# A change to a kernel

A Trainium2 kernel in raw Bass. Each change is traced through the code before it is run; then its result is given, and at the end why.

## The inputs

From the reference program:

~~~python
kernel_name = 'mk_decoder_preln_d1_seqx_r2_f0b5b6'
~~~

The reference program's inputs, by name, type and shape:

~~~text
x: float32 [2, 2048, 512]
ctx_1024: float32 [2, 77, 512]
L0_attn_W_q: float32 [512, 512]
L0_attn_W_k: float32 [512, 512]
L0_attn_W_v: float32 [512, 512]
L0_attn_W_o: float32 [512, 512]
L0_ffn_weights: float32 [512, 512]
L0_ffn_scale: float32 [512]
L0_ffn_bias: float32 [512]
~~~

## The kernel

This version passes the check below. Parts that the changes do not touch are left out, as marked.

~~~python
from contextlib import ExitStack
import numpy as np
import concourse.bass as bass
from concourse import mybir
F32 = mybir.dt.float32
F16 = mybir.dt.float16
ALU = mybir.AluOpType
ACT = mybir.ActivationFunctionType
AX_X = mybir.AxisListType.X
P = 128
B, S, D = 2, 2048, 512
H = 16
DK = D // H
T = 77
NTOK = B * S
CH = D // P
BLK = 512
TB = BLK // P
NBLK = NTOK // BLK
WS = 64.0
EPS = 1e-5
CLIP = 100.0
SM_SCALE = 1.0 / float(np.sqrt(np.float32(DK)))
KT = S // P
UQ = 1024
NU = B * H * S // UQ
NSTEP = NU * KT
SR = 3 * DK
MR = SR
AHEAD = 24
NP = 8
POOL_TILES = (0, 1, 3, 4, 6, 7, 9, 10, 12, 13)
UH = S // UQ
QT = UQ // P
KB = S // 512
HS = UH * KT
ITER = 2 * HS
UNITS = ITER // KT
QB = UQ // 4
TBLK = 256
def after(eng, sem, count):
    if isinstance(count, int) and count <= 0:
        return
    eng.wait_ge(sem, count)
def apart(eng, passed, *waits):
    for sem, c in waits:
        after(eng, sem, c)
    eng.sem_inc(passed)
def decoder_layer(nc, x, ctx_in, wq, wk, wv, wo, wf, fscale, fbias, ident_in, cos_in, sin_in, out):
    r_scr = nc.dram_tensor("r_scr", (2, UQ), F32, kind="Internal").ap()
    q_scr = nc.dram_tensor("q_scr", (B, 2, D, S), F16, kind="Internal").ap()
    k_scr = nc.dram_tensor("k_scr", (B, 2, D, S), F16, kind="Internal").ap()
    att_scr = nc.dram_tensor("att_scr", (D, NTOK), F32, kind="Internal").ap()
# ... lines 54 to 56 left out
    with ExitStack() as top:
        def sb(name, shape, dt, st=top):
            return st.enter_context(nc.sbuf_tensor(name, shape, dt))
        def sem(name, st=top):
            return st.enter_context(nc.semaphore(name))
        ps = top.enter_context(nc.psum_tensor("ps", [P, 8, 512], F32))
        ident = sb("ident", [P, P], F32)
        v_all = sb("v_all", [P, B * H, KT, DK], F32)
        mxs = Maxima(sb, sem, ps, ident, q_scr, k_scr, top)
        project(nc, sb, sem, ps, ident, v_all, mxs, x_t, (wq, wk, wv), ident_in, cos_in, sin_in, q_scr, k_scr)
        wT = {"wo": sb("woT", [P, 2, CH, D], F16)}
        wfT = sb("wfT", [P, CH, D], F16)
        ctxT = sb("ctxT", [P, B, 2, CH, T], F16)
        ctxr = sb("ctxr", [T, B, 2, D], F16)
        fsc = sb("fsc", [P, D], F32)
        fbi = sb("fbi", [P, D], F32)
        late = LateWeights(sb, sem, ps, wT, wfT, ctxT, ctxr, ident, fsc, fbi, ctx_in, wo, wf, fscale, fbias, top)
        nrm = Normaliser(sb, sem, r_scr, att_scr, top)
        inputs = TailInputs(sb, sem, x_s, att_scr, top)
        attend(nc, sb, sem, ps, v_all, mxs, nrm, late, inputs.first)
        tail(nc, sb, sem, ps, wT, wfT, ctxT, ctxr, ident, fsc, fbi, inputs, nrm, out_s)
class Weights:
    BANKS = (2, 3, 4, 5, 6, 7)
    def __init__(self, sb, sem, ps, ident, raw, dram, st):
        self.T = [sb(f"w{m}T", [P, 2, CH, D], F16, st) for m in "qkv"]
        self.ps, self.ident, self.raw, self.dram = ps, ident, raw, dram
        self.w_in = [sem(f"w_in{i}", st) for i in range(3)]
        self.turned = sem("w_turned", st)
        self.hi_done = sem("w_hi", st)
        self.lo_done = sem("w_lo", st)
# ... lines 87 to 90 left out
    def src(self, m, c):
        return self.in_order(m, self.ps[:, self.bank(m, c), :], "p (r e) -> p e r")
    def bank(self, m, c):
        return self.BANKS[(CH * m + c) % len(self.BANKS)]
    def load(self, sp, m):
        sp.dma_start(self.raw[m], self.dram[m].rearrange("(o p) i -> p o i", p=P)).then_inc(self.w_in[m], 16)
    def turn(self, pe, m):
        pe.wait_ge(self.w_in[m], 16)
        for c in range(CH):
            j = CH * m + c
            after(pe, self.hi_done, j - len(self.BANKS) + 1)
            after(pe, self.lo_done, j - len(self.BANKS) + 1)
            for o in range(CH):
                ins = pe.transpose(self.ps[:, self.bank(m, c), o * P:(o + 1) * P], self.raw[m][:, o, c * P:(c + 1) * P],
                                   self.ident[:, :])
            ins.then_inc(self.turned, 1)
    def high(self, act, m):
        for c in range(CH):
            act.wait_ge(self.turned, CH * m + c + 1)
            act.activation(self.dst(m, c, 0), self.src(m, c), ACT.Copy, scale=WS).then_inc(self.hi_done, 1)
    def low(self, dve, m):
        for c in range(CH):
            dve.wait_ge(self.hi_done, CH * m + c + 1)
            dve.scalar_tensor_tensor(self.dst(m, c, 1), self.src(m, c), WS, self.dst(m, c, 0), ALU.mult, ALU.subtract)\
                .then_inc(self.lo_done, 1)
class LateWeights:
    def __init__(self, sb, sem, ps, wT, wfT, ctxT, ctxr, ident, fsc, fbi, ctx_in, wo, wf, fscale, fbias, st):
        self.ps, self.wT, self.wfT, self.ctxT, self.ctxr, self.ident = ps, wT, wfT, ctxT, ctxr, ident
        self.fsc, self.fbi = fsc, fbi
        self.ctx_in, self.w_dram, self.fscale, self.fbias = ctx_in, (wo, wf), fscale, fbias
        self.sb, self.st = sb, st
        self.w_in = [sem(f"late_w_in{i}", st) for i in range(2)]
        self.c_in, self.sc_in = sem("c_in", st), sem("sc_in", st)
        self.signed = sem("signed", st)
        self.turned = sem("late_turned", st)
        self.hi_done, self.lo_done = sem("late_hi", st), sem("late_lo", st)
        self.c_hi = sem("c_hi", st)
        self.jobs = [("wo", c) for c in range(CH)] + [("ctx", b) for b in range(B)] + [("wf", c) for c in range(CH)]
        self.banks = Maxima.BANKS
    def buffers(self, st):
        self.wraw = self.sb("late_wraw", [P, 2, CH, D], F32, st)
        self.craw = self.sb("craw", [T, B, D], F32, st)
    def bank(self, j):
        return self.banks[j % len(self.banks)]
    def dst(self, j, half):
# ... lines 136 to 141 left out
    def src(self, j):
        bank = self.ps[:, self.bank(j), :]
        return bank.rearrange("p (c t) -> p c t", c=CH)[:, :, 0:T] if self.jobs[j][0] == "ctx" else bank
    def load(self, sp):
        for i, w in enumerate(self.w_dram):
            sp.dma_start(self.wraw[:, i, :, :], w.rearrange("(o p) i -> p o i", p=P)).then_inc(self.w_in[i], 16)
        sp.dma_start(self.craw[:, :, :], self.ctx_in.rearrange("b t d -> t b d")).then_inc(self.c_in, 16)
        for t, w in ((self.fsc, self.fscale), (self.fbi, self.fbias)):
            sp.dma_start(t[:, :], w.rearrange("(a d) -> a d", a=1).broadcast_to([P, D])).then_inc(self.sc_in, 16)
    def turn(self, pe, j):
# ... lines 152 to 158 left out
        last = j - len(self.banks)
        after(pe, self.hi_done, last + 1)
        after(pe, self.lo_done, min(last, CH + B - 1) + 1)
        for o in range(CH):
            if m == "ctx":
                ins = pe.transpose(self.ps[:, self.bank(j), o * P:o * P + T], self.craw[:, c, o * P:(o + 1) * P], self.ident[0:T, 0:T])
            else:
                ins = pe.transpose(self.ps[:, self.bank(j), o * P:(o + 1) * P],
                                   self.wraw[:, 0 if m == "wo" else 1, o, c * P:(c + 1) * P], self.ident[:, :])
        ins.then_inc(self.turned, 1)
    def high(self, act, j):
        act.wait_ge(self.turned, j + 1)
        act.activation(self.dst(j, 0), self.src(j), ACT.Copy, scale=1.0 if self.jobs[j][0] == "wf" else WS).then_inc(self.hi_done, 1)
    def low(self, dve, j):
        if self.jobs[j][0] != "wf":
            dve.wait_ge(self.hi_done, j + 1)
            dve.scalar_tensor_tensor(self.dst(j, 1), self.src(j), WS, self.dst(j, 0), ALU.mult, ALU.subtract).then_inc(self.lo_done, 1)
    def ctx_high(self, act):
        act.wait_ge(self.c_in, 16)
# ... lines 178 to 187 left out
def project(nc, sb, sem, ps, ident, v_all, mxs, x_t, w_dram, ident_in, cos_in, sin_in, q_scr, k_scr):
    NT = 2 * CH
    with ExitStack() as st:
# ... lines 191 to 202 left out
        EC, OS, OC, ES = range(4)
# ... lines 204 to 236 left out
        TILES = NT + TB
        REST = range(TILES, AHEAD // 2 + 2)
# ... lines 239 to 244 left out
        with nc.Block() as block:
            @block.sync
            def _(sp):
                sp.dma_start(ident[:, :], ident_in).then_inc(id_in, 16)
                wt.load(sp, 0)
                sp.dma_start(xin[:, 0, :, :], x_t[0, 0]).then_inc(x_in[0], 16)
                wt.load(sp, 1)
                sp.dma_start(xin[:, 1, :, :], x_t[1, 0]).then_inc(x_in[1], 16)
                wt.load(sp, 2)
                sp.dma_start(cos[:, :], cos_in).then_inc(tab_in, 16)
                sp.dma_start(sin[:, :], sin_in).then_inc(tab_in, 16)
                def body(i, b):
                    n = 2 * i + b
                    for o in range(NT):
                        g = NT * n + o
                        m, c0 = columns(o)
                        scr = (q_scr, k_scr)[m]
                        for half, ok in ((0, phi), (1, plo)):
                            sp.wait_ge(ok, g + 1)
                            sp.dma_start(scr[b, half, c0:c0 + P, bass.ds(i * BLK, BLK)],
                                         pair[:, o % 2, half, :]).then_inc(stored[o % 2], 16)
                def load(i, b):
                    n = 2 * i + b
                    sp.wait_ge(normed, TB * (n - 1))
                    sp.dma_start(xin[:, b, :, :], x_t[b, i]).then_inc(x_in[b], 16)
                with sp.Fori(0, NBLK // 2 - 1) as i:
                    for b in range(B):
                        load(i + 1, b)
                        body(i, b)
                body(NBLK // 2 - 1, 0)
                for o in range(2):
                    sp.wait_ge(stored[o], 16 * NT * (NBLK - 1))
                mxs.load(sp, 0, 0, 0)
                mxs.load(sp, 0, 0, 1)
                body(NBLK // 2 - 1, 1)
                mxs.store_max(sp, (0, 0))
                sp.wait_ge(mxs.m_in[0], 16)
                for o in range(2):
                    sp.wait_ge(stored[o], 16 * NT * NBLK)
# ... lines 284 to 311 left out
                def low(i, b):
                    n = 2 * i + b
                    for c in range(CH):
                        dve.wait_ge(xhi, CH * n + c + 1)
                        dve.tensor_tensor(xT[:, b, 1, c, :], ps[:, c % 2, :], xT[:, b, 0, c, :], ALU.subtract).then_inc(xlo, 1)
# ... lines 317 to 447 left out
            def _(act):
                def root(i, b):
                    n = 2 * i + b
                    act.wait_ge(var_ok, n + 1)
                    act.activation(std[:, :], var[:, :], ACT.Sqrt).then_inc(std_ok, 1)
                def high(i, b):
                    n = 2 * i + b
                    after(act, vps, TB * (n - 1))
                    for c in range(CH):
                        act.wait_ge(turned, CH * n + c + 1)
                        act.activation(xT[:, b, 0, c, :], ps[:, c % 2, :], ACT.Copy).then_inc(xhi, 1)
                def split(g, o):
                    act.wait_ge(ro_ok, g + 1)
                    if not (isinstance(g, int) and g < 2):
                        act.wait_ge(stored[o % 2], 16 * (g - o % 2))
                    act.activation(pair[:, o % 2, 0, :], prod[:, o // 2 % 2, (EC, OC)[o % 2], :], ACT.Copy).then_inc(phi, 1)
                def evacuate(i, b, following, last=False):
                    n = 2 * i + b
                    for o in range(NT):
                        g = NT * n + o
                        act.wait_ge(proj, g + 1)
                        after(act, prod_ok, 3 * (NT // 2 * n + o // 2 - 1))
                        after(act, ec_ok, NT // 2 * n + o // 2 - 1)
                        act.activation(raw[:, o % 4, :], ps[:, 2 + o % 2, :], ACT.Copy, scale=1.0 / WS).then_inc(raw_ok, 1)
                        if o >= 2:
                            split(g - 2, o - 2)
                        if o == 6 and following:
                            root(*following)
                    for t in range(TB):
                        act.wait_ge(vps, TB * n + t + 1)
                        act.activation(v_all[:, b * H:(b + 1) * H, i * TB + t, :],
                                       ps[:, v_bank(t, last), :].rearrange("p (h d) -> p h d", h=H), ACT.Copy, scale=1.0 / WS).then_inc(v_ok, 1)
                        if t < 2:
                            split(NT * (n + 1) - 2 + t, NT - 2 + t)
                wt.high(act, 0)
                root(0, 0)
                high(0, 0)
                wt.high(act, 1)
                root(0, 1)
                high(0, 1)
                wt.high(act, 2)
                evacuate(0, 0, (1, 0))
                def two(i, last):
                    high(i, 0)
                    evacuate(i - 1, 1, (i, 1))
                    high(i, 1)
                    evacuate(i, 0, None if last else (i + 1, 0))
                with act.Fori(1, NBLK // 2 - 1) as i:
                    two(i, False)
                two(NBLK // 2 - 1, True)
                evacuate(NBLK // 2 - 1, 1, None, True)
            @block.gpsimd
            def _(pool):
                pool.memset(mxs.ks[MR:MR + 1, :, :], 1.0).then_inc(mxs.row_ok, 1)
                pool.wait_ge(mxs.row_ok, 1)
                pool.wait_ge(tab_in, 32)
                def body(i, b):
                    n = 2 * i + b
                    for o in range(0, NT, 2):
                        g, q = NT * n + o, NT // 2 * n + o // 2
                        even, odd = raw[:, o % 4, :], raw[:, o % 4 + 1, :]
                        apart(pool, pool_passed, (raw_ok, g + 1), (ro_ok, g - 2))
                        pool.tensor_tensor(prod[:, o // 2 % 2, ES, :], even, sin[:, bass.ds(i * BLK, BLK)], ALU.mult).then_inc(prod_ok, 1)
                        apart(pool, pool_passed, (raw_ok, g + 2), (phi, g - 2), (plo, g - 2))
                        pool.tensor_tensor(prod[:, o // 2 % 2, OS, :], odd, sin[:, bass.ds(i * BLK, BLK)], ALU.mult).then_inc(prod_ok, 1)
                        pool.tensor_tensor(prod[:, o // 2 % 2, OC, :], odd, cos[:, bass.ds(i * BLK, BLK)], ALU.mult).then_inc(prod_ok, 1)
                loop(pool, body)
def head_of(s):
    return (s // HS) % 2
def exists(it, s):
    return not (isinstance(it, int) and ITER * it + s >= NSTEP)
class Maxima:
    BANKS = (4, 5, 7)
    TURN_AT = 4
    def __init__(self, sb, sem, ps, ident, q_scr, k_scr, st):
        self.ps, self.ident, self.q_scr, self.k_scr = ps, ident, q_scr, k_scr
        self.qs = sb("qs", [MR + 1, 2, S], F16, st)
        self.ks = sb("ks", [MR + 1, 2, S], F16, st)
        self.rmax = sb("rmax", [P, QT, KB], F32, st)
        self.m8 = sb("m8", [P, QT], F32, st)
        self.mrow = sb("mrow", [QT, P], F16, st)
        self.row_ok = sem("row_ok", st)
        self.qk_in = [sem(f"qk_in{i}", st) for i in range(2)]
        self.mx = sem("mx", st)
        self.md = sem("md", st)
        self.m_all = sem("m_all", st)
        self.m_t = sem("m_t", st)
        self.m_r = sem("m_r", st)
        self.m_in = [sem(f"m_in{i}", st) for i in range(2)]
    def bank(self, i):
        return self.BANKS[(i + (i >= self.TURN_AT)) % 3]
    def load(self, sp, b, i, par):
        EH = DK // 2
        for scr, stack, halves in ((self.q_scr, self.qs, (0, 1, 0)), (self.k_scr, self.ks, (0, 0, 1))):
            for r, half in enumerate(halves):
                for e in range(2):
                    r0 = r * DK + e * EH
                    sp.dma_start(stack[r0:r0 + EH, par, :], scr[b, half, bass.ds(e * (D // 2) + (2 * i + par) * EH, EH), :])\
                        .then_inc(self.qk_in[par], 16)
    def store_max(self, sp, v):
        it, w = v
        u = 4 * it + w
        par, uh = w // UH, w % UH
        sp.wait_ge(self.m_r, u + 1)
        sp.dma_start(self.qs[MR:MR + 1, par, uh * UQ:(uh + 1) * UQ], self.mrow[:, :]).then_inc(self.m_in[par], 16)
    def scores(self, pe, it, s, j):
        if not exists(it, s):
            return
        par, uh, k = head_of(s), (s // KT) % UH, s % KT
        if s % HS == 0 and j == 0:
            pe.wait_ge(self.qk_in[par], 192 * (it + 1 + (0 if s < ITER else 1)))
        idx = 2 * k + j
        qt, kb = idx // KB, idx % KB
        u = UNITS * it + s // KT
        if idx == self.TURN_AT + 2:
            after(pe, self.m_r, u)
        if idx in (self.TURN_AT, self.TURN_AT + 1):
            after(pe, self.md, 2 * KT * u + idx - 1)
        else:
            after(pe, self.md, 2 * KT * u + idx - 2)
        q0 = uh * UQ + qt * P
        pe.matmul(self.ps[:, self.bank(idx), :], self.qs[0:SR, par, q0:q0 + P], self.ks[0:SR, par, kb * 512:(kb + 1) * 512],
                  start=True, stop=True).then_inc(self.mx, 1)
    def turn_max(self, pe, it, s):
        if s % KT != self.TURN_AT // 2 - 1:
            return
        v = 4 * it + s // KT
        if isinstance(v, int) and (v == 0 or v > NU):
            return
        pe.wait_ge(self.m_all, v)
        after(pe, self.md, 2 * KT * v + (self.TURN_AT - 2 if exists(it, s) else 0))
        pe.transpose(self.ps[0:QT, self.BANKS[self.TURN_AT % 3], 0:P], self.m8[:, :], self.ident[:, :]).then_inc(self.m_t, 1)
    def reduce(self, dve, it, s, j):
        if not exists(it, s):
            return
        a = ITER * it + s
        u = 4 * it + s // KT
        idx = 2 * (s % KT) + j
        if idx == 0:
            after(dve, self.m_all, u)
        dve.wait_ge(self.mx, 2 * a + j + 1)
        dve.tensor_reduce(self.rmax[:, idx // KB, idx % KB:idx % KB + 1], self.ps[:, self.bank(idx), :], AX_X, ALU.max).then_inc(self.md, 1)
        if idx == 2 * KT - 1:
            dve.wait_ge(self.md, 2 * a + 2)
            after(dve, self.m_t, u)
            dve.tensor_reduce(self.m8[:, :], self.rmax[:, :, :], AX_X, ALU.max).then_inc(self.m_all, 1)
    def negate(self, dve, it, s):
        if s % KT != self.TURN_AT // 2 - 1:
            return
        v = 4 * it + s // KT
        if isinstance(v, int) and (v == 0 or v > NU):
            return
        dve.wait_ge(self.m_t, v)
        q = s // KT - 2
        if q >= 0:
            dve.wait_ge(self.m_in[q // UH], 16 * (UH * it + q % UH + 1))
        dve.tensor_scalar(self.mrow[:, :], self.ps[0:QT, self.BANKS[self.TURN_AT % 3], 0:P], -1.0, None, ALU.mult).then_inc(self.m_r, 1)
class Normaliser:
    def __init__(self, sb, sem, r_scr, att_scr, st):
        self.r_scr, self.att_scr = r_scr, att_scr
        self.od = sb("od", [P, 2, 2 * QB], F32, st)
        self.d8 = sb("d8", [P, UQ // P], F32, st)
        self.r8 = sb("r8", [P, UQ // P], F32, st)
        self.rb = sb("rb", [P, QB], F32, st)
        self.on = sb("on", [P, QB], F32, st)
        self.od_ok = sem("od_ok", st)
        self.d8_in = sem("d8_in", st)
        self.r8_ok = sem("r8_ok", st)
        self.r8_out = sem("r8_out", st)
        self.rb_in = sem("rb_in", st)
        self.on_ok = sem("on_ok", st)
        self.at_out = sem("at_out", st)
    def invert(self, sp, u, p):
        sp.wait_ge(self.od_ok, u + 1)
        sp.dma_start(self.d8[:, :], self.od[0:P:DK, p, QB:2 * QB]).then_inc(self.d8_in, 16)
        sp.wait_ge(self.r8_ok, u + 1)
        sp.dma_start(self.r_scr[p].rearrange("(p e) -> p e", p=P), self.r8[:, :]).then_inc(self.r8_out, 16)
        sp.wait_ge(self.r8_out, 16 * (u + 1))
        for j in range(4):
            sp.dma_start(self.rb[j * DK:(j + 1) * DK, :],
                         self.r_scr[p:p + 1, j * QB:(j + 1) * QB].broadcast_to([DK, QB])).then_inc(self.rb_in, 16)
    def store(self, sp, b, i, w):
        u = UNITS * (H // 2 * b + i) + w
        par, uh = w // UH, w % UH
        self.invert(sp, u, w % 2)
        sp.wait_ge(self.on_ok, u + 1)
        for j in range(4):
            q0 = uh * UQ + j * QB
            sp.dma_start(self.att_scr[bass.ds((2 * i + par) * DK, DK), b * S + q0:b * S + q0 + QB],
                         self.on[j * DK:(j + 1) * DK, :]).then_inc(self.at_out, 16)
    def reciprocal(self, dve, it, w):
        u = UNITS * it + w + 1
        dve.wait_ge(self.d8_in, 16 * u)
        after(dve, self.r8_out, 16 * (u - 1))
        dve.reciprocal(self.r8[:, :], self.d8[:, :]).then_inc(self.r8_ok, 1)
    def multiply(self, dve, it, w):
        u = UNITS * it + w + 1
        dve.wait_ge(self.rb_in, 64 * u)
        after(dve, self.at_out, 64 * (u - 1))
        dve.tensor_tensor(self.on[:, :], self.od[:, w % 2, 0:QB], self.rb[:, :], ALU.mult).then_inc(self.on_ok, 1)
def attend(nc, sb, sem, ps, v_all, mxs, nrm, late, prefetch):
    NPA = len(POOL_TILES) - 1
    NHEAD = B * H
    qs, ks = mxs.qs, mxs.ks
    with ExitStack() as st:
        late.buffers(st)
        vh = sb("vh", [P, 2, KT, DK], F32, st)
        ones = sb("ones", [P, DK], F32, st)
        psum_p = sb("psum_p", [P, 2, UQ], F32, st)
        pr = sb("pr", [P, NP, UQ], F32, st)
        init = sem("init", st)
        v_copied = sem("v_copied", st)
        sc = sem("sc", st)
        ex = sem("ex", st)
        pv = sem("pv", st)
        ps_p = sem("ps_p", st)
        rs_all = sem("rs_all", st)
        passed = sem("passed", st)
        SC, OV = 0, 6
        def late_job(it, s):
            r = s - (ITER - AHEAD)
            if not isinstance(it, int) or it != NHEAD // 2 - 1 or r < 0:
                return None, False
            j = (r - 3) // 2
            return (j if r >= 3 and r % 2 and j < len(late.jobs) else None), r == 0
        def sweep(eng, step):
            for s in range(ITER):
                step(0, s)
            with eng.Fori(1, NHEAD // 2 - 1) as it:
                for s in range(ITER):
                    step(it, s)
            for s in range(ITER):
                step(NHEAD // 2 - 1, s)
        def adds(tiles, it, s):
            upto = sum(1 for k in tiles if k <= s % KT)
            return (len(tiles) - 1) * (UNITS * it + s // KT) + (max(1, upto - 1) if upto else 0)
        with nc.Block() as block:
            @block.gpsimd
            def _(pool):
                pool.memset(ones[:, :], 1.0).then_inc(init, 1)
                pool.wait_ge(init, 1)
                def step(it, s):
                    k, u = s % KT, UNITS * it + s // KT
                    if k in POOL_TILES[1:]:
                        n = POOL_TILES.index(k)
                        pool.wait_ge(ex, ITER * it + s + 1)
                        acc = psum_p[:, (s // KT) % 2, :]
                        if n == 1:
                            after(pool, rs_all, u - 1)
                            first = pr[:, (s - k + POOL_TILES[0]) % NP, :]
                        else:
                            after(pool, ps_p, NPA * u + n - 1)
                            first = acc
                        pool.tensor_tensor(acc, first, pr[:, s % NP, :], ALU.add).then_inc(ps_p, 1)
                sweep(pool, step)
            @block.sync
            def _(sp):
                late.load(sp)
                def heads(b, i, last):
                    base = H // 2 * b + i
                    nb, ni = (b + 1, 0) if isinstance(i, int) and i + 1 == H // 2 else (b, i + 1)
                    mxs.store_max(sp, (base, 1))
                    nrm.store(sp, b, i, 0)
                    mxs.store_max(sp, (base, 2))
                    if not last:
                        sp.wait_ge(sc, ITER * base + HS)
                        mxs.load(sp, nb, ni, 0)
                    nrm.store(sp, b, i, 1)
                    mxs.store_max(sp, (base, 3))
                    nrm.store(sp, b, i, 2)
                    if not last:
                        mxs.store_max(sp, (base + 1, 0))
                        sp.wait_ge(sc, ITER * base + 2 * HS)
                        mxs.load(sp, nb, ni, 1)
                    if last:
                        sp.wait_ge(nrm.at_out, 64 * NU // B)
                        prefetch(sp)
                    else:
                        nrm.store(sp, b, i, 3)
                for b in range(B):
                    with sp.Fori(0, H // 2 - 1) as i:
                        heads(b, i, False)
                    heads(b, H // 2 - 1, b == B - 1)
            @block.tensor
            def _(pe):
                pe.wait_ge(init, 1)
                pe.wait_ge(mxs.row_ok, 1)
                def scores(it, s):
                    g = ITER * it + s
                    par, uh, k = head_of(s), (s // KT) % UH, s % KT
                    if k == 0:
                        pe.wait_ge(mxs.m_in[par], 16 * (UH * it + uh + 1))
                    after(pe, ex, g - 1)
                    for j in range(2):
                        q0 = uh * UQ + j * 512
                        ins = pe.matmul(ps[:, SC + 2 * (s % 2) + j, :], ks[:, par, k * P:(k + 1) * P], qs[:, par, q0:q0 + 512],
                                        start=True, stop=True)
                    ins.then_inc(sc, 1)
                def values(it, s):
                    g = ITER * it + s
                    par, k = head_of(s), s % KT
                    if s % HS == 0:
                        pe.wait_ge(v_copied, 2 * it + par + 1)
                    if k == 0:
                        after(pe, nrm.od_ok, UNITS * it + s // KT)
                    pe.wait_ge(ex, g + 1)
                    for j in range(4):
                        ins = pe.matmul(ps[DK * j:DK * j + DK, OV, 0:QB], vh[:, par, k, :], pr[:, s % NP, j * QB:(j + 1) * QB],
                                        start=(k == 0), stop=(k == KT - 1), skip_group_check=True,
                                        tile_position=(0, DK * j))
                    if k not in POOL_TILES:
                        ins = row_sums(pr[:, s % NP, :])
                    ins.then_inc(pv, 1)
                    up = (s // KT) % 2
                    if k == KT - 1:
                        pe.wait_ge(ps_p, adds(POOL_TILES, it, s))
                        row_sums(psum_p[:, up, :]).then_inc(rs_all, 1)
                def row_sums(p):
                    for j in range(4):
                        ins = pe.matmul(ps[DK * j:DK * j + DK, OV, QB:2 * QB], ones[:, :], p[:, j * QB:(j + 1) * QB],
                                        start=False, stop=False, skip_group_check=True, tile_position=(0, DK * j))
                    return ins
                def step(it, s):
                    scores(it, s)
                    sa = s + AHEAD
                    mxs.scores(pe, it, sa, 0)
                    if s >= 1:
                        values(it, s - 1)
                    elif not (isinstance(it, int) and it == 0):
                        values(it - 1, ITER - 1)
                    mxs.scores(pe, it, sa, 1)
                    mxs.turn_max(pe, it, sa)
                    j, _ = late_job(it, s)
                    if j is not None:
                        if j == 0:
                            pe.wait_ge(mxs.md, 2 * NSTEP)
                            pe.wait_ge(mxs.m_r, NU)
                        late.turn(pe, j)
                sweep(pe, step)
                values(NHEAD // 2 - 1, ITER - 1)
            @block.scalar
            def _(act):
                def evacuate(u, p):
                    act.wait_ge(rs_all, u)
                    after(act, nrm.on_ok, u - 2)
                    act.activation(nrm.od[:, p, :], ps[:, OV, :], ACT.Copy).then_inc(nrm.od_ok, 1)
                def copy(it, par):
                    apart(act, passed, (pv, HS * (2 * it + par - 1)))
                    act.activation(vh[:, par, :, :], v_all[:, 2 * it + par, :, :], ACT.Copy).then_inc(v_copied, 1)
                def step(it, s):
                    g = ITER * it + s
                    act.wait_ge(sc, g + 1)
                    after(act, pv, g - NP + 1)
                    if (s - NP) % KT in POOL_TILES:
                        after(act, ps_p, adds(POOL_TILES, it, s - NP))
                    act.activation(pr[:, s % NP, :], ps[:, SC + 2 * (s % 2):SC + 2 * (s % 2) + 2, :].rearrange("p a n -> p (a n)"),
                                   ACT.Exp, scale=SM_SCALE).then_inc(ex, 1)
                    if s % KT == 0 and not (isinstance(it, int) and g == 0):
                        evacuate(UNITS * it + s // KT, (s // KT - 1) % 2)
                    if s % HS == 11:
                        if s < HS:
                            copy(it, 1)
                        elif not (isinstance(it, int) and it == NHEAD // 2 - 1):
                            copy(it + 1, 0)
                    j, start = late_job(it, s)
                    if start:
                        late.ctx_high(act)
                    if j is not None:
                        late.high(act, j)
                copy(0, 0)
                sweep(act, step)
                evacuate(NU, 1)
            @block.vector
            def _(dve):
                def step(it, s):
                    for j in range(2):
                        mxs.reduce(dve, it, s + AHEAD, j)
                    mxs.negate(dve, it, s + AHEAD)
                    j, start = late_job(it, s)
                    if start:
                        late.early(dve)
                    if j is not None:
                        late.low(dve, j)
                    for at, do in ((5, nrm.reciprocal), (9, nrm.multiply)):
                        if s % KT == at:
                            if s >= KT:
                                do(dve, it, s // KT - 1)
                            elif not (isinstance(it, int) and it == 0):
                                do(dve, it - 1, UNITS - 1)
                sweep(dve, step)
class TailInputs:
    def __init__(self, sb, sem, x_s, att_scr, st):
        TT = TBLK // P
        self.x_s, self.att = x_s, att_scr.rearrange("(c p) (b s) -> b p c s", p=P, b=B)
        self.xin = sb("xin3", [P, 2, TT, D], F32, st)
        self.aT = sb("aT", [P, 2, CH, TBLK], F32, st)
        self.x_in = [sem(f"x_in3{p}", st) for p in range(2)]
        self.a_in = [sem(f"a_in3{p}", st) for p in range(2)]
# ... lines 846 to 853 left out
def tail(nc, sb, sem, ps, wT, wfT, ctxT, ctxr, ident, fsc, fbi, inputs, nrm, out_s):
    TT = TBLK // P
    NB = NTOK // TBLK
    G = 4
    HC = CH // 2
    with ExitStack() as st:
# ... lines 860 to 890 left out
        A_BANK, C_BANK, D_BANK, H_BANK = 6, 4, 4, 0
        T_BANK = {"D": 0, "B": 2}
        SPLITS = ((0, 0), (1, 0), (0, 1))
        class Slot:
            def __init__(self, k, r):
                self.k, self.r = k, r
            def block(self, off):
# ... lines 898 to 912 left out
            def _(sp):
                def load_attention(sl, off):
                    if blk := sl.block(off):
                        m, b, i, _, par, _ = blk
                        after(sp, a_hi, m - 1)
                        after(sp, a_lo, m - 1)
                        inputs.load_attention(sp, b, i, par)
                def load_x(sl, off):
                    if blk := sl.block(off):
                        m, b, i, _, par, _ = blk
                        after(sp, taken["A"], TT * (m - 1))
                        inputs.load_x(sp, b, i, par)
                def store(sl):
                    if blk := sl.block(3):
                        m, b, i, _, par, _ = blk
                        apart(sp, sp_passed, (final, TT * (m + 1)))
                        sp.dma_start(out_s[b, i], y[:, par, :, :]).then_inc(o_out[par], 16)
                def body(sl):
                    load_attention(sl, -2)
                    load_x(sl, -2)
                    store(sl)
                nrm.store(sp, B - 1, H // 2 - 1, UNITS - 1)
                sp.wait_ge(nrm.at_out, 64 * NU)
                slots(sp, body)
                for b in range(2):
                    sp.wait_ge(o_out[b], 16 * NB // 2)
            @block.tensor
            def _(pe):
                def turn(g, sl, off, src, k):
                    if not (blk := sl.block(off)):
                        return
                    m = blk[0]
                    pe.wait_ge(normed[k], TT * (m + 1))
                    if g == "D":
                        pe.wait_ge(g_ok, min(m + 2, NB) if isinstance(m, int) else m + 2)
                    after(pe, t_lo[g], HC * m)
                    for c in range(CH):
                        for t in range(TT):
                            o = (c % 2) * TBLK + t * P
                            ins = pe.transpose(ps[:, T_BANK[g] + c // 2, o:o + P], src[:, t, c * P:(c + 1) * P], ident[:, :])
                        if c % 2:
                            ins.then_inc(turned[g], 1)
                def tiles(g, bank, m, terms):
                    for t in range(TT):
                        pairs = terms(t)
                        for k, (lhs, rhs) in enumerate(pairs):
                            ins = pe.matmul(ps[:, bank + t, :], lhs, rhs, start=(k == 0), stop=(k == len(pairs) - 1))
                        ins.then_inc(tile[g], 1)
                def body(sl):
                    turn("D", sl, 3, xh2, 1)
                    turn("B", sl, 1, xh1, 0)
                    if blk := sl.block(2):
                        m, b = blk[:2]
                        pe.wait_ge(g_lo, m + 1)
                        after(pe, taken["D"], TT * (m - 1))
                        tiles("C", C_BANK, m, lambda t: [(gT[:, a, t * P:(t + 1) * P], ctxr[:, b, r, :]) for a, r in SPLITS])
                    if blk := sl.block(0):
                        m, par = blk[0], blk[4]
                        pe.wait_ge(a_lo, m + 1)
                        after(pe, taken["A"], TT * m)
                        tiles("A", A_BANK, m, lambda t: [(aP[:, par, a, c, t * P:(t + 1) * P], wT["wo"][:, r, c, :])
                                                         for c in range(CH) for a, r in SPLITS])
                    if blk := sl.block(3):
                        m = blk[0]
                        pe.wait_ge(t_lo["D"], HC * (m + 1))
                        pe.wait_ge(taken["C"], TT * min(m + 2, NB) if isinstance(m, int) else TT * (m + 2))
                        tiles("D", D_BANK, m, lambda t: [(xT2[:, a, c, t * P:(t + 1) * P], wfT[:, c, :])
                                                         for c in range(CH) for a in (0, 1)])
                    if blk := sl.block(1):
                        m, b = blk[:2]
                        pe.wait_ge(t_lo["B"], HC * (m + 1))
                        after(pe, t_lo["D"], HC * (m - 1))
                        after(pe, g_ok, m)
                        n = 0
                        for c in range(CH):
                            for a, r in SPLITS:
                                ins = pe.matmul(ps[0:T, H_BANK, 0:TBLK], ctxT[:, b, a, c, :], xT1[:, r, c, :],
                                                start=(n == 0), stop=(n == 3 * CH - 1))
                                n += 1
                        ins.then_inc(h_ok, 1)
                slots(pe, body)
            @block.scalar
            def _(act):
                def attention(sl, off):
                    if not (blk := sl.block(off)):
                        return
                    m, par, count = blk[0], blk[4], blk[5]
                    act.wait_ge(a_in[par], 16 * (count + 1))
                    after(act, tile["A"], TT * (m - 1))
                    act.activation(aP[:, par, 0, :, :], aT[:, par, :, :], ACT.Copy).then_inc(a_hi, 1)
                def high(g, sl, off, dst):
                    if not (blk := sl.block(off)):
                        return
                    for c in range(HC):
                        act.wait_ge(turned[g], HC * blk[0] + c + 1)
                        act.activation(dst[:, 0, 2 * c:2 * c + 2, :], ps[:, T_BANK[g] + c, :].rearrange("p (a t) -> p a t", a=2),
                                       ACT.Copy).then_inc(t_hi[g], 1)
                def root(k, sl, off):
                    if not (blk := sl.block(off)):
                        return
                    act.wait_ge(var_ok[k], blk[0] + 1)
                    act.activation(std[:, k, :], var[:, k, :], ACT.Sqrt).then_inc(std_ok[k], 1)
                def body(sl):
                    high("D", sl, 3, xT2)
                    high("B", sl, 1, xT1)
                    root(1, sl, 2)
                    attention(sl, -1)
                    root(0, sl, 0)
                    if blk := sl.block(1):
                        m = blk[0]
                        act.wait_ge(h_ok, m + 1)
                        after(act, g_lo, m)
                        act.activation(gf[:, :], ps[0:T, H_BANK, 0:TBLK], ACT.Gelu_apprx_tanh, scale=1.0 / WS).then_inc(g_ok, 1)
                        act.wait_ge(g_ok, m + 1)
                        act.activation(gT[:, 0, :], gf[:, :], ACT.Copy).then_inc(g_hi, 1)
                attention(Slot(0, 0), 0)
                slots(act, body)
            @block.vector
            def _(dve):
                def low(g, sl, off, dst):
                    if not (blk := sl.block(off)):
                        return
                    for c in range(HC):
                        dve.wait_ge(t_hi[g], HC * blk[0] + c + 1)
                        dve.tensor_tensor(dst[:, 1, 2 * c:2 * c + 2, :], ps[:, T_BANK[g] + c, :].rearrange("p (a t) -> p a t", a=2),
                                          dst[:, 0, 2 * c:2 * c + 2, :], ALU.subtract).then_inc(t_lo[g], 1)
# ... lines 1039 to 1089 left out
            def _(pool):
                def attention(sl, off):
                    if not (blk := sl.block(off)):
                        return
                    m, par = blk[0], blk[4]
                    pool.wait_ge(a_hi, m + 1)
                    pool.tensor_tensor(aP[:, par, 1, :, :], aT[:, par, :, :], aP[:, par, 0, :, :], ALU.subtract).then_inc(a_lo, 1)
                def body(sl):
                    attention(sl, -1)
                    if blk := sl.block(3):
                        m, _, _, ring, par, _ = blk
                        for t in range(TT):
                            n = TT * m + t
                            pool.wait_ge(taken["D"], n + 1)
                            pool.tensor_tensor(y[:, par, t, :], y[:, par, t, :], fbi[:, :], ALU.add).then_inc(biased, 1)
                            apart(pool, pool_passed, (biased, n + 1))
                            pool.tensor_scalar(y[:, par, t, :], y[:, par, t, :], CLIP, -CLIP, ALU.min, ALU.max).then_inc(clipped, 1)
                            pool.wait_ge(clipped, n + 1)
                            pool.tensor_tensor(y[:, par, t, :], y[:, par, t, :], xr[:, ring, t, :], ALU.add).then_inc(final, 1)
                attention(Slot(0, 0), 0)
                slots(pool, body)
_INS = ["x", "ctx_1024", "L0_attn_W_q", "L0_attn_W_k", "L0_attn_W_v", "L0_attn_W_o",
# ... lines 1112 to 1114 left out
    ident = np.eye(P, dtype=f)
# ... lines 1116 to 1118 left out
def kernel(**inputs):
# ... lines 1120 to 1123 left out
    for name in _INS:
        a = np.ascontiguousarray(inputs[name])
        arrays[f"in_{name}"] = a
        args.append(nc.dram_tensor(f"in_{name}", a.shape, mybir.dt.from_np(a.dtype), kind="ExternalInput").ap())
    for name, a in _constants().items():
        arrays[f"const_{name}"] = a
        args.append(nc.dram_tensor(f"const_{name}", a.shape, mybir.dt.from_np(a.dtype), kind="ExternalInput").ap())
    args.append(nc.dram_tensor("out_0", (B, S, D), F32, kind="ExternalOutput").ap())
# ... lines 1132 to 1135 left out
~~~

## The check

Each version is built for the chip and then run in the instruction-level simulator with its race detector on. The run must end, and the outputs must be finite and agree with the reference within bounds. A version can fail by a data race, a semaphore race, a deadlock, NaN or inf, wrong values, a read of memory that it has not written, or a refusal by the build. The simulator fills memory that was never written with NaN and refuses most reads of bytes that still belong to an earlier tile.

## Change 1, to the kernel above

~~~diff
--- before.py
+++ after.py
@@ -29,7 +29,7 @@
 MR = SR
 AHEAD = 24
 NP = 8
-POOL_TILES = (0, 1, 3, 4, 6, 7, 9, 10, 12, 13)
+POOL_TILES = (0, 1, 3, 4, 6, 7, 9, 10, 12, 13, 15)
 UH = S // UQ
 QT = UQ // P
 KB = S // 512
@@ -62,7 +62,8 @@
         ps = top.enter_context(nc.psum_tensor("ps", [P, 8, 512], F32))
         ident = sb("ident", [P, P], F32)
         v_all = sb("v_all", [P, B * H, KT, DK], F32)
-        mxs = Maxima(sb, sem, ps, ident, q_scr, k_scr, top)
+        nrm = Normaliser(sb, sem, r_scr, att_scr, top)
+        mxs = Maxima(sb, sem, ps, ident, q_scr, k_scr, nrm.sum_ok, top)
         project(nc, sb, sem, ps, ident, v_all, mxs, x_t, (wq, wk, wv), ident_in, cos_in, sin_in, q_scr, k_scr)
         wT = {"wo": sb("woT", [P, 2, CH, D], F16)}
         wfT = sb("wfT", [P, CH, D], F16)
@@ -71,7 +72,6 @@
         fsc = sb("fsc", [P, D], F32)
         fbi = sb("fbi", [P, D], F32)
         late = LateWeights(sb, sem, ps, wT, wfT, ctxT, ctxr, ident, fsc, fbi, ctx_in, wo, wf, fscale, fbias, top)
-        nrm = Normaliser(sb, sem, r_scr, att_scr, top)
         inputs = TailInputs(sb, sem, x_s, att_scr, top)
         attend(nc, sb, sem, ps, v_all, mxs, nrm, late, inputs.first)
         tail(nc, sb, sem, ps, wT, wfT, ctxT, ctxr, ident, fsc, fbi, inputs, nrm, out_s)
@@ -519,13 +519,15 @@
 class Maxima:
     BANKS = (4, 5, 7)
     TURN_AT = 4
-    def __init__(self, sb, sem, ps, ident, q_scr, k_scr, st):
+    def __init__(self, sb, sem, ps, ident, q_scr, k_scr, sum_ok, st):
+        self.sum_ok = sum_ok
         self.ps, self.ident, self.q_scr, self.k_scr = ps, ident, q_scr, k_scr
         self.qs = sb("qs", [MR + 1, 2, S], F16, st)
         self.ks = sb("ks", [MR + 1, 2, S], F16, st)
         self.rmax = sb("rmax", [P, QT, KB], F32, st)
         self.m8 = sb("m8", [P, QT], F32, st)
         self.mrow = sb("mrow", [QT, P], F16, st)
+        self.turn_bank = self.BANKS[self.TURN_AT % 3]
         self.row_ok = sem("row_ok", st)
         self.qk_in = [sem(f"qk_in{i}", st) for i in range(2)]
         self.mx = sem("mx", st)
@@ -561,6 +563,8 @@
         u = UNITS * it + s // KT
         if idx == self.TURN_AT + 2:
             after(pe, self.m_r, u)
+            if not (isinstance(u, int) and u < 3):
+                pe.wait_ge(self.sum_ok, u - 2)
         if idx in (self.TURN_AT, self.TURN_AT + 1):
             after(pe, self.md, 2 * KT * u + idx - 1)
         else:
@@ -576,7 +580,7 @@
             return
         pe.wait_ge(self.m_all, v)
         after(pe, self.md, 2 * KT * v + (self.TURN_AT - 2 if exists(it, s) else 0))
-        pe.transpose(self.ps[0:QT, self.BANKS[self.TURN_AT % 3], 0:P], self.m8[:, :], self.ident[:, :]).then_inc(self.m_t, 1)
+        pe.transpose(self.ps[0:QT, self.turn_bank, 0:P], self.m8[:, :], self.ident[:, :]).then_inc(self.m_t, 1)
     def reduce(self, dve, it, s, j):
         if not exists(it, s):
             return
@@ -601,7 +605,7 @@
         q = s // KT - 2
         if q >= 0:
             dve.wait_ge(self.m_in[q // UH], 16 * (UH * it + q % UH + 1))
-        dve.tensor_scalar(self.mrow[:, :], self.ps[0:QT, self.BANKS[self.TURN_AT % 3], 0:P], -1.0, None, ALU.mult).then_inc(self.m_r, 1)
+        dve.tensor_scalar(self.mrow[:, :], self.ps[0:QT, self.turn_bank, 0:P], -1.0, None, ALU.mult).then_inc(self.m_r, 1)
 class Normaliser:
     def __init__(self, sb, sem, r_scr, att_scr, st):
         self.r_scr, self.att_scr = r_scr, att_scr
@@ -611,6 +615,7 @@
         self.rb = sb("rb", [P, QB], F32, st)
         self.on = sb("on", [P, QB], F32, st)
         self.od_ok = sem("od_ok", st)
+        self.sum_ok = sem("sum_ok", st)
         self.d8_in = sem("d8_in", st)
         self.r8_ok = sem("r8_ok", st)
         self.r8_out = sem("r8_out", st)
@@ -618,7 +623,10 @@
         self.on_ok = sem("on_ok", st)
         self.at_out = sem("at_out", st)
     def invert(self, sp, u, p):
-        sp.wait_ge(self.od_ok, u + 1)
+        if isinstance(u, int) and u == NU - 1:
+            sp.wait_ge(self.od_ok, u + 1)
+        else:
+            sp.wait_ge(self.sum_ok, u + 1)
         sp.dma_start(self.d8[:, :], self.od[0:P:DK, p, QB:2 * QB]).then_inc(self.d8_in, 16)
         sp.wait_ge(self.r8_ok, u + 1)
         sp.dma_start(self.r_scr[p].rearrange("(p e) -> p e", p=P), self.r8[:, :]).then_inc(self.r8_out, 16)
@@ -647,6 +655,7 @@
         dve.tensor_tensor(self.on[:, :], self.od[:, w % 2, 0:QB], self.rb[:, :], ALU.mult).then_inc(self.on_ok, 1)
 def attend(nc, sb, sem, ps, v_all, mxs, nrm, late, prefetch):
     NPA = len(POOL_TILES) - 1
+    SUM_AT = (mxs.TURN_AT // 2 - 1 - AHEAD) % KT
     NHEAD = B * H
     qs, ks = mxs.qs, mxs.ks
     with ExitStack() as st:
@@ -661,7 +670,7 @@
         ex = sem("ex", st)
         pv = sem("pv", st)
         ps_p = sem("ps_p", st)
-        rs_all = sem("rs_all", st)
+        rs_p = sem("rs_p", st)
         passed = sem("passed", st)
         SC, OV = 0, 6
         def late_job(it, s):
@@ -693,7 +702,7 @@
                         pool.wait_ge(ex, ITER * it + s + 1)
                         acc = psum_p[:, (s // KT) % 2, :]
                         if n == 1:
-                            after(pool, rs_all, u - 1)
+                            after(pool, rs_p, u - 1)
                             first = pr[:, (s - k + POOL_TILES[0]) % NP, :]
                         else:
                             after(pool, ps_p, NPA * u + n - 1)
@@ -703,31 +712,33 @@
             @block.sync
             def _(sp):
                 late.load(sp)
-                def heads(b, i, last):
+                def heads(b, i, before, last):
                     base = H // 2 * b + i
                     nb, ni = (b + 1, 0) if isinstance(i, int) and i + 1 == H // 2 else (b, i + 1)
                     mxs.store_max(sp, (base, 1))
+                    if before:
+                        nrm.store(sp, *before, UNITS - 1)
+                    mxs.store_max(sp, (base, 2))
                     nrm.store(sp, b, i, 0)
-                    mxs.store_max(sp, (base, 2))
                     if not last:
                         sp.wait_ge(sc, ITER * base + HS)
                         mxs.load(sp, nb, ni, 0)
+                    mxs.store_max(sp, (base, 3))
                     nrm.store(sp, b, i, 1)
-                    mxs.store_max(sp, (base, 3))
-                    nrm.store(sp, b, i, 2)
-                    if not last:
-                        mxs.store_max(sp, (base + 1, 0))
-                        sp.wait_ge(sc, ITER * base + 2 * HS)
-                        mxs.load(sp, nb, ni, 1)
                     if last:
                         sp.wait_ge(nrm.at_out, 64 * NU // B)
                         prefetch(sp)
                     else:
-                        nrm.store(sp, b, i, 3)
+                        mxs.store_max(sp, (base + 1, 0))
+                    nrm.store(sp, b, i, 2)
+                    if not last:
+                        sp.wait_ge(sc, ITER * base + 2 * HS)
+                        mxs.load(sp, nb, ni, 1)
                 for b in range(B):
-                    with sp.Fori(0, H // 2 - 1) as i:
-                        heads(b, i, False)
-                    heads(b, H // 2 - 1, b == B - 1)
+                    heads(b, 0, (b - 1, H // 2 - 1) if b else None, False)
+                    with sp.Fori(1, H // 2 - 1) as i:
+                        heads(b, i, (b, i - 1), False)
+                    heads(b, H // 2 - 1, (b, H // 2 - 2), b == B - 1)
             @block.tensor
             def _(pe):
                 pe.wait_ge(init, 1)
@@ -758,14 +769,13 @@
                     if k not in POOL_TILES:
                         ins = row_sums(pr[:, s % NP, :])
                     ins.then_inc(pv, 1)
-                    up = (s // KT) % 2
-                    if k == KT - 1:
-                        pe.wait_ge(ps_p, adds(POOL_TILES, it, s))
-                        row_sums(psum_p[:, up, :]).then_inc(rs_all, 1)
-                def row_sums(p):
+                    if isinstance(it, int) and g == NSTEP - 1:
+                        pe.wait_ge(ps_p, NPA * NU)
+                        row_sums(psum_p[:, (s // KT) % 2, :]).then_inc(rs_p, 1)
+                def row_sums(p, bank=OV, start=False):
                     for j in range(4):
-                        ins = pe.matmul(ps[DK * j:DK * j + DK, OV, QB:2 * QB], ones[:, :], p[:, j * QB:(j + 1) * QB],
-                                        start=False, stop=False, skip_group_check=True, tile_position=(0, DK * j))
+                        ins = pe.matmul(ps[DK * j:DK * j + DK, bank, QB:2 * QB], ones[:, :], p[:, j * QB:(j + 1) * QB],
+                                        start=start, stop=False, skip_group_check=True, tile_position=(0, DK * j))
                     return ins
                 def step(it, s):
                     scores(it, s)
@@ -777,18 +787,25 @@
                         values(it - 1, ITER - 1)
                     mxs.scores(pe, it, sa, 1)
                     mxs.turn_max(pe, it, sa)
+                    if s % KT == SUM_AT and not (isinstance(it, int) and it == 0 and s < KT):
+                        u = UNITS * it + s // KT
+                        pe.wait_ge(ps_p, NPA * u)
+                        row_sums(psum_p[:, (s // KT - 1) % 2, :], mxs.turn_bank, True).then_inc(rs_p, 1)
                     j, _ = late_job(it, s)
                     if j is not None:
                         if j == 0:
                             pe.wait_ge(mxs.md, 2 * NSTEP)
                             pe.wait_ge(mxs.m_r, NU)
+                            pe.wait_ge(nrm.sum_ok, NU - 1)
                         late.turn(pe, j)
                 sweep(pe, step)
                 values(NHEAD // 2 - 1, ITER - 1)
             @block.scalar
             def _(act):
                 def evacuate(u, p):
-                    act.wait_ge(rs_all, u)
+                    act.wait_ge(pv, KT * u)
+                    if isinstance(u, int) and u == NU:
+                        act.wait_ge(rs_p, NU)
                     after(act, nrm.on_ok, u - 2)
                     act.activation(nrm.od[:, p, :], ps[:, OV, :], ACT.Copy).then_inc(nrm.od_ok, 1)
                 def copy(it, par):
@@ -819,6 +836,12 @@
                 evacuate(NU, 1)
             @block.vector
             def _(dve):
+                def add_sums(dve, it, w):
+                    u = UNITS * it + w + 1
+                    dve.wait_ge(nrm.od_ok, u)
+                    dve.wait_ge(rs_p, u)
+                    sums = nrm.od[:, w % 2, QB:2 * QB]
+                    dve.tensor_tensor(sums, ps[:, mxs.turn_bank, QB:2 * QB], sums, ALU.add).then_inc(nrm.sum_ok, 1)
                 def step(it, s):
                     for j in range(2):
                         mxs.reduce(dve, it, s + AHEAD, j)
@@ -828,13 +851,15 @@
                         late.early(dve)
                     if j is not None:
                         late.low(dve, j)
-                    for at, do in ((5, nrm.reciprocal), (9, nrm.multiply)):
+                    for at, do, back in ((SUM_AT, add_sums, 1), (13, nrm.reciprocal, 1), (1, nrm.multiply, 2)):
                         if s % KT == at:
-                            if s >= KT:
-                                do(dve, it, s // KT - 1)
+                            w = s // KT - back
+                            if w >= 0:
+                                do(dve, it, w)
                             elif not (isinstance(it, int) and it == 0):
-                                do(dve, it - 1, UNITS - 1)
+                                do(dve, it - 1, w + UNITS)
                 sweep(dve, step)
+                nrm.multiply(dve, NHEAD // 2 - 1, UNITS - 2)
 class TailInputs:
     def __init__(self, sb, sem, x_s, att_scr, st):
         TT = TBLK // P
~~~

### Trace

1. Hunks in order.
   - `POOL_TILES` gains 15, so it has 11 entries and `NPA` = 10.
   - `Normaliser` is built before `Maxima`, which receives `sum_ok` and names `turn_bank`.
   - `Maxima.scores` gains a wait on `sum_ok` at idx 6.
   - `turn_max` and `negate` use `turn_bank`.
   - `Normaliser` gains the semaphore `sum_ok`, and `invert` waits on it, or on `od_ok` for unit 63.
   - `SUM_AT` is new, and `rs_all` becomes `rs_p`.
   - SP's `heads` is reordered, with the fourth store moved into the next call.
   - PE's pool row sums move from bank 6 to `turn_bank`, columns 256:512, except for the last unit.
   - PE's job 0 gains `pe.wait_ge(nrm.sum_ok, NU - 1)`.
   - `evacuate` waits on `pv`.
   - DVE gains `add_sums`, and `reciprocal` and `multiply` move to k=13 and k=1.

2. Constants: KT=16, ITER=64, UNITS=4, NU=64, NSTEP=1024, AHEAD=24. `SUM_AT` = (2-1-24)%16 = 9. `turn_bank` = BANKS[4%3] = BANKS[1] = 5. At global unit q, k=9, the lookahead step has sa%16 = 1, so `turn_max` runs with v=q+2, and PE then adds the sums of unit q-1.

3. Is bank 5 free of maxima scores when the sums are written? The score banks for idx 0..6 are 4,5,7,4,7,4,5. Before the transpose, `turn_max` waits for md at 32v+2, so idx 0 and 1 of the lookahead unit have been reduced. The next score in bank 5 is idx 6, at lookahead k=3, which is real unit q k=11. It waits for `m_r` at q+2 and `sum_ok` at q. DVE supplies that count at unit q k=9. For q=1 the lookahead unit is 3 and the wait is 1; for q=30 the wait is 30. The score accesses are ordered.

4. Can `negate` meet the new row sums? PE issues the transpose into `ps[0:8, 5, 0:128]`, then waits only for `ps_p` before it writes `ps[0:32, 5, 256:512]` with j=0. DVE's `negate` reads the transpose after `m_t`. No line makes the sums wait for `m_r`. The bytes are disjoint, but the bank and quadrant are the same. The Trainium skill's PSUM page says that a TensorE write and a VectorE access to one bank and quadrant at the same time raise a collision, even at disjoint columns. First place: q=1, v=3, s=25. The Pool sums of unit 0 may already be complete there, so the two can overlap. This is a real hazard. Whether it is met depends on timing.

5. Does `start=True` for the sums damage the transpose? The four matmuls cover four quadrants, one each. The same page says that the flag clears bits and leaves data alone, so columns 0:128 survive. Later scores use `start=True`. No value fault here.

6. Pool buffers: pool tiles 1,3,4,6,7,9,10,12,13,15 give ten increments per unit. PE waits for 10q at unit q, the total for units 0..q-1. Buffer q%2 is rewritten in unit q after `rs_p` reaches q-1, which the sums of unit q-2 supply. The final sum waits for 640 and raises `rs_p` to 64. Counts agree.

7. Bank 6: at unit q k=0, ACT waits for `pv` at 16q, so every direct product and row sum of unit q-1 has finished. The next `values` at k=0 waits for `od_ok` at q. `add_sums` waits for both `od_ok` and `rs_p` at q before reading bank 5 and `od`. It takes one PSUM input and one SBUF input, which is legal on DVE. For the last unit, the additional `rs_p` wait covers the sum kept in bank 6.

8. `od` reuse: `evacuate(q, ...)` overwrites the slot of unit q-3 after `on_ok` reaches q-2. The multiply of unit q-3 is issued at unit q-1 k=1, so it comes earlier. Before it reads `od`, `invert` waits for the count raised by `add_sums`, so the denominator is complete. The body of `multiply` is among the names said to be partly omitted, but the printed method shows its waits.

9. SP ordering: `store_max(base,1)` is ready at unit 4*base k=9. The preceding unit's store then needs the multiply at unit 4*base+1 k=1, whose maximum row has already been sent. The next pair has the same form. The load for par 0 precedes its use at real unit 4*base+2 k=8, since the preceding store finishes at k=1. The load for par 1 follows the store that completes at unit 4*base+4 k=1 and is needed at k=8 there. No cycle in these trips.

10. Now the late jobs. `late_job` requires it=15 and r=s-40. Job 0 has r=3, so s=43, which is unit 60+2 = 62, k=11. PE there waits:
   - `mxs.md` at 2048: the last lookahead score is at s=39, so this can be met.
   - `mxs.m_r` at 64: v=64 is turned at s=41, so this can be met.
   - `nrm.sum_ok` at 63.

11. Can `sum_ok` reach 63 before s=43? Its only increment is in `add_sums`, once at k=9 of each unit q from 1. At it=15, s=41, w=2-1=1 and u=60+1+1=62, so the count becomes 62. The next call is at s=57, where w=2 and u=63. Before the add it does `dve.wait_ge(rs_p, 63)`.

12. Who supplies `rs_p` 63? PE increments it at `s % KT == SUM_AT`, giving 62 at s=41 and 63 at s=57. The other increment, in `values` at g=1023, comes later still. PE's stream is stopped at s=43 by the `sum_ok` wait, 14 steps before the instruction that would produce `rs_p` 63. DVE cannot raise `sum_ok` to 63 without it. Could `late.turn`'s omitted lines help? The wait precedes that call in the PE program, so they cannot. The cycle is PE s=43 → DVE `add_sums` u=63 → PE s=57.

13. Does the branch really run? `sweep` ends with `step(NHEAD // 2 - 1, s)`, that is it=15 as an integer, and s=43 gives r=3, odd, j=0. The wait is unconditional in that branch. No timing changes it.

14. Weighing: step 12 gives a circular wait on every schedule. Step 4 gives an earlier same-bank hazard at disjoint bytes, dependent on overlap and on how the detector treats it. The certain fault ranks first. The forecast is that the kernel stalls in the last iteration at late job 0, with a reported bank conflict as the main alternative.

Verdict before the run: it deadlocks (chance of passing: 2 in 100).

### Result

The version failed with a data race.

~~~text
PsumBankConflict: PSUM bank conflict (core 0): DVE READ(ps) and the earlier PE WRITE(ps) both use PSUM bank 5, partitions 0-31, and nothing orders them: the earlier instruction is PE instruction #1616 and engine DVE is only synchronized with PE instructions through #1615.
Prior Instruction I-4824 :  PE Matmult wait:S[ps_p]>=10 out=[dt.float32@ps_set+2816:[[4096, 32], [1, 256]]] in=[dt.float32@psum_p_set:[[2048, 128], [1, 256]], dt.float32@ones_set:[[32, 128], [1, 32]]] start_tensor_calc=True stop_tensor_calc=False tile_size=(128, 32) tile_position=(0, 0) 
Current Instruction I-8746 : DVE TensorScalarPtr wait:S[m_in0]>=32 out=[dt.float16@mrow_set:[[128, 8], [1, 128]]] in=[dt.float32@ps_set+2560:[[4096, 8], [1, 128]], -1] op0=AluOpType.mult reverse0=False op1=AluOpType.bypass reverse1=False apply_transpose=False is_tensor_scalar_addr=False is_scalar_tensor_tensor=False is_tensor_tensor_scan=False negate_second_output=False  update:S[m_r]++1
~~~

## Trying a fix

Step 4: PE #1616, the `ps_p>=10` sums, meets `negate` (`m_in0>=32`) in bank 5. The sums need `m_r`. Steps 10-12's cycle needs mending too: at s=57 sums share bank 5 with jobs 4 and 7, so waits must fence both, replacing job 0's 63.

~~~diff
--- before.py
+++ after.py
@@ -790,4 +790,8 @@
                     if s % KT == SUM_AT and not (isinstance(it, int) and it == 0 and s < KT):
                         u = UNITS * it + s // KT
+                        pe.wait_ge(mxs.m_r, min(u + 2, NU) if isinstance(u, int) else u + 2)
+                        if isinstance(u, int) and u == NU - 1:
+                            pe.wait_ge(late.hi_done, CH + 1)
+                            pe.wait_ge(late.lo_done, CH + 1)
                         pe.wait_ge(ps_p, NPA * u)
                         row_sums(psum_p[:, (s // KT - 1) % 2, :], mxs.turn_bank, True).then_inc(rs_p, 1)
@@ -797,5 +801,6 @@
                             pe.wait_ge(mxs.md, 2 * NSTEP)
                             pe.wait_ge(mxs.m_r, NU)
-                            pe.wait_ge(nrm.sum_ok, NU - 1)
+                        if late.bank(j) == mxs.turn_bank:
+                            pe.wait_ge(nrm.sum_ok, UNITS * it + (s - SUM_AT) // KT)
                         late.turn(pe, j)
                 sweep(pe, step)
~~~

`negate` now finishes before the sums enter bank 5; its count stops at 64. Jobs 1, 4 and 7 wait for `sum_ok` 62, 62 and 63, each already suppliable. At s=57 the sums wait for job 4's two readers, counts 5 and 5; job 7 has no `low` ahead of `add_sums`, so no cycle appears. The left-out late and tail lines are the remaining risk; a pass is likely. Chance of passing: 84 in 100.

The patched version passed the check.

The run confirms that no reported race or stall is left; the patched version was not run on a chip. The patch cures the fault: PE's sums now follow `negate`, giving up their overlap. No run tested the late-job waits alone, so they rest on the recount; job 4's wait for 62 repeats job 1's. The try called the left-out late and tail lines a risk, without guessing at their content.

## Why change 1 failed

The deciding rule is the one in the message: one PSUM bank, partitions 0-31, two engines, and no order between them. Disjoint columns do not help. Before the change the pool sums went to bank 6, and the next score in bank 5 waited for `m_r`, so `negate` was protected.

The PSUM page of the Trainium skill says that a TensorE write and a VectorE read of one bank and quadrant at the same time raise `PSUM_COLLISION` and corrupt the read. A chip would be harmed when the two overlap; not run.

The trace in hindsight. Step 4 found the exact pair and place but closed with "Whether it is met depends on timing". That is true of a chip, but the check does not need the two to overlap in time. The detector asks for an ordering, and the quoted waits, `m_t` for DVE and `ps_p` for the sums, provide none.

Step 14 then ranked by certainty alone. Even with the stall certain, s = 25 of iteration 0 comes long before s = 43 of iteration 15. The printed wait lists and loop positions showed this before the run.

The deadlock in steps 10 to 13 recounts correctly: `sum_ok` stops at 62 while PE needs 63 and has yet to issue the sums of s = 57. The race stopped the simulator first, so no run showed it. The trace did not go on to the late jobs in bank 5, which at s = 57 also meet the sums. The patched version drops the wait for 63 at job 0, makes the jobs in bank 5 wait until `add_sums` has read the sums already issued, and holds the sums of s = 57 until job 4 has been read.

One remark in step 8 is false but changes nothing: `multiply` is printed in full, and no mark leaves out part of it.

To carry over. When a change adds accesses to a PSUM bank that another engine already uses, list which semaphore orders each pair of accesses by bank and quadrant, even at disjoint columns. Rank an unordered pair by where it first occurs, since the detector needs a missing order and not an actual overlap.
